# A change to a kernel

A Trainium2 kernel in raw Bass. Each change is traced through the code before it is run; then its result is given, and at the end why.

## The inputs

From the reference program:

~~~python
kernel_name = 'mk_flamingo_gated_d4_seqx_r8_b9ae39'
~~~

The reference program's inputs, by name, type and shape:

~~~text
x: float32 [8, 56, 128]
ctx_1024: float32 [8, 1500, 128]
mask_BxS2_ff1: float32 [8, 1500]
mask_BxS2_bk0: bool [8, 1500]
g_xattn: float32 [4]
g_ffn: float32 [4]
L0_xattn_wq: float32 [128, 128]
L0_xattn_wk: float32 [128, 128]
L0_xattn_wv: float32 [128, 128]
L0_xattn_ln_gamma: float32 [128]
L0_xattn_ln_beta: float32 [128]
L0_xattn_dense_w: float32 [128, 128]
L0_xattn_dense_b: float32 [128]
L0_ffn_w_gate: float32 [512, 128]
L0_ffn_w_up: float32 [512, 128]
L0_ffn_w_down: float32 [128, 512]
L1_xattn_q_w: float32 [128, 128]
L1_xattn_q_b: float32 [128]
L1_xattn_k_w: float32 [128, 128]
L1_xattn_k_b: float32 [128]
L1_xattn_v_w: float32 [128, 128]
L1_xattn_v_b: float32 [128]
L1_xattn_o_w: float32 [128, 128]
L1_xattn_o_b: float32 [128]
L1_ffn_router_w: float32 [16, 128]
L1_ffn_gate_up_w: float32 [16, 128, 256]
L1_ffn_down_w: float32 [16, 128, 128]
L1_ffn_shared_gate_w: float32 [256, 128]
L1_ffn_shared_up_w: float32 [256, 128]
L1_ffn_shared_down_w: float32 [128, 256]
L2_xattn_ln_x_w: float32 [128]
L2_xattn_ln_x_b: float32 [128]
L2_xattn_ln_l_w: float32 [128]
L2_xattn_ln_l_b: float32 [128]
L2_xattn_Wq: float32 [128, 512]
L2_xattn_Wkv: float32 [128, 1024]
L2_xattn_q_scale: float32 [64]
L2_xattn_k_scale: float32 [64]
L2_xattn_Wo: float32 [512, 128]
L2_xattn_ln_o_w: float32 [128]
L2_xattn_ln_o_b: float32 [128]
L2_ffn_w1: float32 [512, 128]
L2_ffn_b1: float32 [512]
L2_ffn_w2: float32 [128, 512]
L2_ffn_b2: float32 [128]
L2_ffn_gamma: float32 [128]
L2_ffn_beta: float32 [128]
L3_xattn_Wv: float32 [128, 128]
L3_xattn_Wk: float32 [128, 128]
L3_xattn_Wq: float32 [128, 128]
L3_xattn_Wo: float32 [128, 128]
L3_xattn_bo: float32 [128]
L3_ffn_gate_w: float32 [8, 128]
L3_ffn_gate_up_w: float32 [8, 1024, 128]
L3_ffn_down_w: float32 [8, 128, 512]
~~~

## The kernel

This version passes the check below. Parts that the changes do not touch are left out, as marked.

~~~python
from contextlib import ExitStack, contextmanager
import numpy as np
import concourse.bass as bass
from concourse import mybir
F32 = mybir.dt.float32
F16 = mybir.dt.float16
BF16 = mybir.dt.bfloat16
U8 = mybir.dt.uint8
ALU = mybir.AluOpType
ACT = mybir.ActivationFunctionType
AX = mybir.AxisListType
D = 128
B = 8
S = 56
N = B * S
NT = 4
TT = N // NT
# ... lines 18 to 21 left out
H16, HD16 = 16, 8
# ... lines 23 to 31 left out
for _name, _n in (("ident", D), ("blk", D), ("causal", S), ("cosq", N), ("sinq", N), ("cosk", N), ("sink", N),
                  ("rot", D), ("mean", D), ("hmask", 16), ("numA", 3 * D), ("denA", 3 * D),
# ... lines 34 to 37 left out
def constants():
# ... lines 39 to 43 left out
    put("ident", np.eye(D))
    put("blk", f[:, None] // HD16 == f[None, :] // HD16)
    causal = np.where(np.arange(S)[None, :] > np.arange(64)[:, None], NEG, 0.0)
    put("causal", np.concatenate([causal, causal]))
    half = HD16 // 2
# ... lines 49 to 52 left out
    put("sink", sin)
    put("cosq", cos * np.float32(HD16 ** -0.5))
    put("sinq", sin * np.float32(HD16 ** -0.5))
    rot = np.zeros((D, D))
    for i in f:
        if i % HD16 < half:
            rot[i + half, i] = -1.0
        else:
            rot[i - half, i] = 1.0
    put("rot", rot)
    put("mean", np.ones((D, D)))
    put("hmask", f[:, None] // HD16 == np.arange(16)[None, :])
    num_a, den_a = np.zeros((D, 3, D)), np.zeros((D, 3, D))
    num_b, den_b = np.zeros((D, 2, D)), np.zeros((D, 2, D))
    for g in range(4):
        for h in range(3):
            for d in range(HD16):
                num_a[32 * g + 8 * h + d, h, (3 * g + h) * 8 + d] = 1.0
                den_a[32 * g + 24, h, (3 * g + h) * 8 + d] = 1.0
    for g in range(2):
        for h in range(2):
            for d in range(HD16):
                num_b[32 * g + 8 * h + d, h, (12 + 2 * g + h) * 8 + d] = 1.0
                den_b[32 * g + 16, h, (12 + 2 * g + h) * 8 + d] = 1.0
    put("numA", num_a)
    put("denA", den_a)
    put("numB", num_b)
    put("denB", den_b)
    put("rank", np.tile(16.0 - np.arange(16), (D, 1)))
    put("gmask", f[:, None] // 32 == np.arange(4)[None, :])
    sel = np.zeros((D, 2, 4, D), np.float16)
    for g in range(4):
        for hh in range(4):
            for d in range(HD16):
                src = (4 * g + hh) * 8 + d
                sel[src, 0, g, 32 * hh + 8 + d] = 1.0
                sel[src, 0, g, 32 * hh + 16 + d] = 1.0
                sel[src, 1, g, 32 * hh + 24 + d] = 1.0
    pad = np.zeros((2, 8, C), np.float16)
    pad[0] = 1.0
    return c, sel, pad
A_LOADS = 8
N_LOADS = 14
# ... lines 96 to 105 stand in the diff
class Chain:
    def __init__(self, eng, sem):
        self.eng, self.sem, self.n, self.turns = eng, sem, 0, None
    def step(self, ins):
        ins.then_inc(self.sem, 1)
        self.n += 1
    def sync(self):
        self.eng.wait_ge(self.sem, self.n if self.turns is None else self.turns + self.n)
    def link(self, ins):
        self.step(ins)
        self.sync()
    @contextmanager
    def loop(self, i, per_turn, turns):
        before = self.n
        self.turns = i * per_turn
        yield
        assert self.n - before == per_turn, self.n - before
        self.turns = None
        self.n = before + per_turn * turns
class Count:
    def __init__(self, eng, sem):
        self.eng, self.sem, self.n = eng, sem, 0
    def next(self, k=1):
        self.n += k
        self.eng.wait_ge(self.sem, self.n)
def a_uses(b):
    return 0 if isinstance(b, int) and b == 0 else 21 * b - 12
def build(nc, io, out):
    ctx = ExitStack()
    with ctx:
        def sb(name, shape, dt=F32):
            return ctx.enter_context(nc.sbuf_tensor(name, shape, dt))[tuple(slice(0, n) for n in shape)]
        def sem(name):
            return ctx.enter_context(nc.semaphore(name))
# ... lines 140 to 143 left out
        d_att = nc.dram_tensor("d_att", (B, H16, S, HD16), F32).ap()
# ... lines 145 to 147 left out
        ps = ctx.enter_context(nc.psum_tensor("ps", [128, 8, 512], F32))
        cst = sb("cst", [D, CST_N])
        sel = sb("sel", [D, 2, 4, D], F16)
        vec = sb("vec", [D, len(V128), D])
# ... lines 152 to 180 left out
        def cs(name, rows=D):
            a, b = CST[name]
            return cst[0:rows, a:b]
        ident = cs("ident")
        def spread(name, rows=TT, n=NT):
            return vec[0:rows, V128.index(name), :].unsqueeze(1).broadcast_to([rows, n, D])
# ... lines 187 to 224 left out
        xT3 = carve([D, N])
# ... lines 226 to 242 left out
        kvt = carve([D, B, D])
# ... lines 244 to 246 left out
        c56 = carve([TT, NT, D])
        c56T = carve([D, N])
        k1T = carve([D, N])
        q1T = carve([D, N + 8])
        v1 = carve([S, B, H16, HD16 + 1])
        w_l1 = carve([D, 4, D])
        w_col1 = carve([D, 2])
# ... lines 254 to 296 left out
        at[0] = core_end
        h3 = [carve([D, 4, N]) for _ in range(2)]
        ld_c = [sem(f"context_loaded{i}") for i in range(2)]
        ld_a, ld_w = sem("first_weights_loaded"), sem("weights_loaded")
        a_ready, v3_ones = sem("first_weights_ready"), sem("l3_value_blocks_set")
        ld_x = sem("x_loaded")
        st = [sem(f"context_results_stored{i}") for i in range(2)]
        a_full, a_free = sem("act_banks_full"), sem("act_banks_free")
        d_full, d_free = sem("dve_banks_full"), sem("dve_banks_free")
        v3_free = sem("value_banks_free")
        wsum_in, wsum = sem("weight_sums_ready"), sem("weight_sums_summed")
        w_ready = sem("weights_ready")
        c_var, c_sd = sem("context_variance"), sem("context_deviation")
        c_hat, c_lned = sem("context_normalised"), sem("context_affine")
        l0_var, l0_sd = sem("l0_variance"), sem("l0_deviation")
        l0_kn, l0_kaff = sem("l0_keys_normalised"), sem("l0_keys_affine")
        l0_w, l0_rhs = sem("l0_value_weights"), sem("l0_rhs_ready")
        l0_kp = sem("l0_kprime_ready")
        k_hi_ready, cln_hi = sem("l3_k_hi_ready"), sem("context_hi_ready")
        qt_hi = sem("l2_queries_hi_ready")
        sq_used = sem("l2_squares_used")
        acc_full, acc_used = sem("kv_sums_full"), sem("kv_sums_used")
        rn_sq, rn_sd = sem("l2_key_squares"), sem("l2_key_norms")
        dve_s, pool_s, act_s = sem("dve_steps"), sem("pool_steps"), sem("act_steps")
        pe_passed = sem("tensor_waits_passed")
        operand, product = sem("operand_ready"), sem("product_ready")
        to_act, from_act = sem("act_input_ready"), sem("act_output_ready")
        ln_var, ln_rstd = sem("variance_ready"), sem("rstd_ready")
        ctx_done = sem("context_pass_done")
# ... lines 326 to 331 stand in the diff
        l1_o, l1_on, l1_ot = sem("l1_out"), sem("l1_out_normalised"), sem("l1_out_transposed")
        l1_done = sem("l1_pair_done")
        ex_ld = [sem(f"expert_loaded{i}") for i in range(2)]
        ex_gu, ex_act, ex_h = sem("expert_gate_up"), sem("expert_activated"), sem("expert_hidden")
        ex_dn, ex_w, ex_acc = sem("expert_down"), sem("expert_weighted"), sem("expert_added")
        ld_m = sem("layer_weights_loaded")
        st_m = sem("latents_stored")
        l2_ld = [sem(f"l2_loaded{i}") for i in range(2)]
        l2_s, l2_sc, l2_p, l2_pv = sem("l2_sim"), sem("l2_scaled"), sem("l2_probs"), sem("l2_pv_tile")
        l2_m = sem("l2_joined_matrices")
        ld_rn = sem("latent_key_norms_loaded")
        l2_zero = sem("l2_queries_zeroed")
        l2_on, l2_t, l2_done = sem("l2_out_normalised"), sem("l2_out_transposed"), sem("l2_batch_done")
        l3_ld = [[sem(f"l3_keys_loaded{i}_{u}") for u in range(3)] for i in range(2)]
        l3_ldv = [sem(f"l3_values_loaded{i}") for i in range(2)]
        l3_pad = sem("l3_pad_loaded")
        l3_q, l3_mx, l3_mxd = sem("l3_queries_ready"), sem("l3_max_sim"), sem("l3_max_done")
        l3_dg, l3_sh, l3_row = sem("l3_maxima_ready"), sem("l3_maxima_turned"), sem("l3_shift_rows_ready")
        l3_s, l3_p, l3_pv, l3_o = sem("l3_sim"), sem("l3_probs"), sem("l3_pv_tile"), sem("l3_out_copied")
        st_out = sem("out_stored")
        lat_ready, l3_free, out_ready = sem("latents_ready"), sem("l2_memory_free"), sem("out_ready")
        block = ctx.enter_context(nc.Block())
        def batch(t, b):
            names = "abcd"[:len(t.shape) - 2]
            return t[bass.ds(b, 1)].rearrange("o p " + " ".join(names) + " -> (o p) " + " ".join(names))
        k3_in = d_k3.rearrange("n g e (s d) c -> n s (g e) d c", s=3)
        @block.sync
        def _(sp):
            def load_context(b, p):
# ... lines 361 to 365 left out
            first = [(ident, io["cst"][:, 0:D]), (w_l0[:, 0, :], io["L0_wk"]), (w_l0[:, 1, :], io["L0_wv"]),
                     (w_k3, io["L3_wkT"]), (w_v3, io["L3_wvT"]),
                     (em, io["mask"].rearrange("b (p j) -> p b j", j=KT)), (w_k2, io["L2_wk"]),
                     (vec[:, 0:n_first, :], io["vec"][0:n_first].unsqueeze(0).broadcast_to([D, n_first, D]))]
            for dst, src in first:
                sp.dma_start(dst, src).then_inc(ld_a, 16)
            load_context(1, 1)
            rest = [(wraw, io["wquant"]), (cst[:, D:CST_N], io["cst"][:, D:CST_N]),
                    (vec[:, n_first:, :], io["vec"][n_first:].unsqueeze(0)
                     .broadcast_to([D, len(V128) - n_first, D])),
                    (sel, io["sel"]), (kmask, io["kmask"].rearrange("b (p j) -> p b j", j=KT)),
                    (w_q0, io["L0_wq"]), (w_d0, io["L0_wd"]), (w_r3, io["L3_router"]), (w_q3, io["L3_wqT"]),
                    (w_o3, io["L3_woT"]), (qks, io["qks"].unsqueeze(0).broadcast_to([D, 2, HD8])),
                    (b1v, io["b1"].unsqueeze(0).broadcast_to([D, FF])),
                    (gates, io["gates"].unsqueeze(0).broadcast_to([D, 8])),
                    (x, io["x"].rearrange("(t p) d -> p t d", p=TT))]
            for dst, src in rest:
                sp.dma_start(dst, src).then_inc(ld_w, 16)
# ... lines 384 to 404 left out
            for e in range(2):
                sp.dma_start(c56[S * e:S * e + S], io["ctx"].rearrange("(t e) s d -> e s t d", e=2)[e, 0:S])\
                    .then_inc(l1_ld, 16)
            sp.dma_start(w_l1, io["L1_w"]).then_inc(l1_ld, 16)
            sp.dma_start(w_col1, io["L1_cols"]).then_inc(l1_ld, 16)
            sp.dma_start(w_r1, io["L1_router"]).then_inc(l1_ld, 16)
            for dst, name in ((w_kT2, "L2_wkT"), (w_vT2, "L2_wvT"), (w_o2, "L2_wo"), (w_q2, "L2_wq"),
                              (qk_col, "qk_cols")):
                sp.dma_start(dst, io[name]).then_inc(ld_m, 16)
# ... lines 414 to 417 left out
            sp.wait_ge(l0_att, 1)
            sp.dma_start(d_att.rearrange("b h n e -> n (b h) e"), at0.rearrange("n b (h e) -> n (b h) e", h=H16))\
# ... lines 420 to 442 left out
            sp.wait_ge(ln_rstd, RSTD["latent_k"])
# ... lines 444 to 463 left out
            for p in range(2):
                for hh in range(4):
                    sp.dma_start(kst[p][32 * hh:32 * hh + 8],
                                 io["pad"][min(hh, 1)].unsqueeze(1).broadcast_to([8, 4, C])).then_inc(l3_pad, 16)
# ... lines 468 to 492 left out
        def _(pe):
            op = Count(pe, operand)
            def transposes(src, k):
                for t in range(NT):
                    last = pe.transpose(ps[0:D, k, TT * t:TT * t + TT], src[:, t, :], ident[0:TT, 0:TT])
                last.then_inc(product, 1)
            def by_tokens(srcT, w, k, cols=D):
# ... lines 500 to 502 left out
                mm.then_inc(product, 1)
# ... lines 504 to 523 left out
            def context(b, p, loads, first=False):
# ... lines 525 to 533 left out
                for u in range(3):
                    k = bank_a(b, u)
                    for j in range(4):
                        mm = pe.transpose(ps[0:D, k, KP * j:KP * j + KP], c_in[p][:, 4 * u + j, :],
                                          ident[0:KP, 0:KP])
# ... lines 539 to 559 left out
                                       start=True, stop=True)
                    mm.then_inc(d_full, 1)
                if first:
                    pe.wait_ge(wsum_in, 1)
                    pe.matmul(ps[0:D, 7, 0:5], cs("mean"), mw, start=True, stop=True).then_inc(wsum, 1)
                else:
                    l2_keys(b, 1 - p, 9)
                pe.wait_ge(c_lned, b + 1)
                for u in range(3):
                    k = bank_d(6 + u)
                    for j in range(4):
                        mm = pe.transpose(ps[0:D, k, KP * j:KP * j + KP], cln[p][:, 4 * u + j, :],
                                          ident[0:KP, 0:KP])
                    mm.then_inc(d_full, 1)
            context(0, 0, 1, first=True)
            with pe.Fori(0, B // 2 - 1) as i:
                context(2 * i + 1, 1, i + 1)
                context(2 * i + 2, 0, i + 2)
            context(B - 1, 1, B // 2)
            l0_sums(B - 1, 1)
            l2_keys(B, 1, 0)
            op.next()
            for b in range(B):
                mm = pe.transpose(ps[0:D, b // 4, D * (b % 4):D * (b % 4) + D], kv_all[:, b, 0:D], ident)
            mm.then_inc(product, 1)
            op.next()
            for b in range(B):
                mm = pe.matmul(ps[0:D, 2 + b // 4, D * (b % 4):D * (b % 4) + D], kvt[:, b, :], w_l0[:, 1, :],
                               start=True, stop=True)
# ... lines 589 to 596 stand in the diff
            for b in range(B):
                pe.matmul(ps[0:S, 6 + b // 4, D * (b % 4):D * (b % 4) + D], xT[:, S * b:S * b + S], kvm[:, b, :],
                          start=True, stop=True)
# ... lines 600 to 616 stand in the diff
            by_tokens(xT2, w_d0[:, :], 0)
            def quantised_ffn(first, n_first, second):
                op.next()
                zps = ps[0:D, 0, 0:256].bitcast(BF16)
                for t in range(NT):
                    mm = pe.transpose(zps[:, TT * t:TT * t + TT], zq[:, t, :], ident_h[0:TT, 0:TT])
                mm.then_inc(product, 1)
                op.next()
                for t in range(NT):
                    for m in range(n_first):
                        mm = pe.matmul(ps[0:TT, t + 4 * m, :], zqT[:, TT * t:TT * t + TT], wquant[:, first + m, :],
                                       start=True, stop=True)
                mm.then_inc(product, 1)
                op.next()
                for c in range(4):
                    hps = ps[0:D, c // 2, 256 * (c % 2):256 * (c % 2) + 256].bitcast(BF16)
                    for t in range(NT):
                        mm = pe.transpose(hps[:, TT * t:TT * t + TT], hq[:, t, D * c:D * c + D],
                                          ident_h[0:TT, 0:TT])
                mm.then_inc(product, 1)
                op.next()
                for t in range(NT):
                    for c in range(4):
                        mm = pe.matmul(ps[0:TT, 2, D * t:D * t + D], hqT[:, c, TT * t:TT * t + TT],
                                       wquant[:, second, D * c:D * c + D], start=(c == 0), stop=(c == 3))
                mm.then_inc(product, 1)
            pe.wait_ge(w_ready, 1)
            quantised_ffn(0, 2, 2)
            op.next()
            transposes(z, 0)
            op.next()
            pe.matmul(ps[0:D, 1, 0:N], w_l1[:, 0, :], xT, start=True, stop=True).then_inc(product, 1)
            op.next()
            pe.matmul(ps[0:D, 2, 0:N], cs("rot"), q1T[:, 0:N], start=True, stop=True).then_inc(product, 1)
            op.next()
            def scores1(i):
                pe.wait_ge(l1_kq, i + 1)
                if i:
                    pe.wait_ge(l1_sr, i)
                for e in range(2):
                    at = (2 * i + e) * S
                    for half in range(2):
                        mm = pe.matmul(ps[64 * e:64 * e + 64, half, 0:8 * S], q1T[:, at:at + 64],
                                       kblk[i % 2][:, e, 8 * half:8 * half + 8, :].rearrange("p h s -> p (h s)"),
                                       start=True, stop=True)
                mm.then_inc(l1_s, 1)
            def turn_probs1(i):
                pe.wait_ge(l1_p, i + 1)
                for h in range(16):
                    mm = pe.transpose(ps[0:S, 2 + h // 4, D * (h % 4):D * (h % 4) + D], pr1[i % 2][:, h, :], ident)
# ... lines 667 to 672 stand in the diff
                    for h in range(16):
                        mm = pe.matmul(ps[64 * e:64 * e + 64, 6, 9 * h:9 * h + 9], pT1[:, h, 64 * e:64 * e + 64],
                                       v1[:, 2 * i + e, h, :], start=True, stop=True)
                mm.then_inc(l1_o, 1)
            def turn_out1(i):
                pe.wait_ge(l1_on, i + 1)
                if i:
                    pe.wait_ge(l1_done, i)
                pe.transpose(ps[0:D, 7, 0:D], o1, ident).then_inc(l1_ot, 1)
            scores1(0)
            for i in range(1, NT + 1):
                if i < NT:
                    scores1(i)
                if i > 1:
                    turn_out1(i - 2)
                turn_probs1(i - 1)
                out1(i - 1)
            turn_out1(NT - 1)
            pe.wait_ge(l1_done, NT)
            by_tokens(xT2, w_l1[:, 3, :], 0)
            pe.wait_ge(ld_m, 5 * 16)
            for h in range(H8):
                r, c = 64 * (h % 2), h // 2
                mm = pe.matmul(ps[0:D, 6 + h % 2, D * c:D * c + D], w_vT2[r:r + 64, c, :], w_o2[r:r + 64, c, :],
                               start=True, stop=True)
            mm.then_inc(l2_m, 1)
            op.next()
            transposes(z, 0)
            op.next()
# ... lines 702 to 711 left out
            def expert1(turn, s, more=True):
# ... lines 713 to 718 left out
                for t in range(NT):
                    mm = pe.matmul(ps[0:TT, 6 + s % 2, D * t:D * t + D],
                                   (xT2, xT3)[s % 2][:, TT * t:TT * t + TT], w1(s % G1, s // G1 % 2, 2),
# ... lines 722 to 733 left out
            for w in (w_q2, w_k2):
                for t in range(NT):
                    mm = pe.matmul(ps[0:TT, t if w is w_q2 else 4 + t, :], xT[:, TT * t:TT * t + TT], w,
                                   start=True, stop=True)
                    if w is w_q2 or t == NT - 1:
                        mm.then_inc(product, 1)
            op.next()
            for c in range(4):
                for t in range(NT):
                    mm = pe.transpose(ps[0:D, c, TT * t:TT * t + TT], big[:, t, D * c:D * c + D],
                                      ident[0:TT, 0:TT])
            mm.then_inc(product, 1)
            op.next()
            for h in range(H8):
                mm = pe.matmul(ps[0:D, (4 + h) % 8, 0:N], w_kT2[:, h // 2, :], qT2[:, h, :], start=True, stop=True)
                if h % 4 == 3:
                    mm.then_inc(product, 1)
# ... lines 751 to 761 left out
            def pv2(b, p, t):
                rows = KP if t < KT else S
                pe.wait_ge(l2_p, (KT + 1) * b + t + 3)
                for c in range(4):
                    dst = ps[0:TT, 4 + 2 * p, 129 * c:129 * c + 129] if c < 3 else ps[0:TT, 5 + 2 * p, 0:129]
                    mm = pe.matmul(dst, pexp[(t + p) % 2][0:rows, TT * c:TT * c + TT], cln_s[p][0:rows, t, :],
                                   start=(t == 0 and c in (0, 3)), stop=(t == KT), skip_group_check=True)
                mm.then_inc(l2_pv, 1)
            def turn2(b):
                pe.wait_ge(l2_on, b)
                pe.wait_ge(l2_done, b)
                for c in range(4):
                    mm = pe.transpose(ps[0:D, 2, TT * c:TT * c + TT], onrm[:, c, :], ident[0:TT, 0:TT])
# ... lines 775 to 796 left out
            mm.then_inc(product, 1)
# ... lines 798 to 801 left out
            pe.matmul(ps[0:D, 1, 0:N], w_q3[:, :], xT, start=True, stop=True).then_inc(product, 1)
# ... lines 803 to 806 left out
            mm.then_inc(product, 1)
# ... lines 808 to 816 left out
            def turn_maxima(bn):
                pe.wait_ge(l3_dg, bn + 1)
                pe.transpose(ps[0:8, MAX_BANKS[0], 0:TT], m3, ident[0:TT, 0:TT]).then_inc(l3_sh, 1)
# ... lines 820 to 868 left out
            for k, names in enumerate((("numA", "numB"), ("denA", "denB"))):
                parts = [(cs(names[0])[:, D * h:D * h + D], oA[:, :, h, :]) for h in range(3)]
                parts += [(cs(names[1], 64)[:, D * h:D * h + D], oB[:, :, h, :]) for h in range(2)]
# ... lines 872 to 874 left out
            mm.then_inc(product, 1)
# ... lines 876 to 908 left out
        def _(act):
# ... lines 910 to 925 left out
            def context(b, p, loads, first=False, more=True):
                for u in range(3):
                    k = bank_a(b, u)
                    act.copy(cT[p][:, 4 * u:4 * u + 4, :].rearrange("p j n -> p (j n)"), ps[0:D, k, 0:4 * KP])\
# ... lines 930 to 933 left out
                for u in range(3):
                    act.wait_ge(d_full, 9 * b + u + 1)
                    act.copy(k_hi[p][:, 500 * u:500 * u + 500], ps[0:D, 3 + u, 0:500]).then_inc(k_hi_ready, 1)
                act.wait_ge(l0_kn, b + 1)
                for u in range(6):
# ... lines 939 to 942 left out
                    act.copy(kraw[:, 2 * u:2 * u + 2, :], src[:, :, 0, :]).then_inc(a_free, 1)
                if first:
                    act.wait_ge(v3_ones, 4)
                for u in range(3):
                    act.wait_ge(d_full, 9 * b + 3 + u + 1)
                    src = ps[0:KP, 3 + u, :].rearrange("p (j n) -> p j n", j=4)
                    dst = v3[p][:, 4 * u:4 * u + 4, :]
                    act.copy(dst[:, :, 0:128].rearrange("p j (g c) -> p j g c", c=32)[:, :, :, 0:24],
                             src[:, :, 0:96].rearrange("p j (g c) -> p j g c", c=24))
                    act.copy(dst[:, :, 128:192].rearrange("p j (g c) -> p j g c", c=32)[:, :, :, 0:16],
                             src[:, :, 96:128].rearrange("p j (g c) -> p j g c", c=16))\
                        .then_inc(v3_free, 1)
                def deviations():
                    if more:
                        deviation(b + 1)
                    act.wait_ge(l0_var, b + 1)
                    act.activation(sm[:, 8, :], sm[:, 7, :], ACT.Sqrt).then_inc(l0_sd, 1)
                if first:
                    deviations()
                else:
                    l2_squares(b, 9, deviations)
                for u in range(3):
                    act.wait_ge(d_full, 9 * b + 6 + u + 1)
                    act.copy(clnT[p][:, 0, 500 * u:500 * u + 500], ps[0:D, 3 + u, 0:500]).then_inc(cln_hi, 1)
            context(0, 0, 1, first=True)
            with act.Fori(0, B // 2 - 1) as i:
                context(2 * i + 1, 1, i + 1)
                context(2 * i + 2, 0, i + 2)
            context(B - 1, 1, B // 2, more=False)
            l2_squares(B, 0)
            act.wait_ge(rn_sq, 1)
            rn_flat = rn[:, :, :, :].rearrange("p b t h -> p (b t h)")
# ... lines 975 to 980 stand in the diff
            def heads_joined1(i):
                act.wait_ge(l1_ot, i + 1)
                act.copy(xT2[:, 2 * i * S:2 * (i + 1) * S].rearrange("p (e s) -> p e s", e=2),
                         ps[0:D, 7, 0:D].rearrange("p (e s) -> p e s", e=2)[:, :, 0:S]).then_inc(l1_done, 1)
            for i in range(NT):
                act.wait_ge(l1_m, i + 1)
                if i > 1:
                    act.wait_ge(l1_t, i - 1)
                act.activation(pr1[i % 2], sc1[i % 2], ACT.Exp).then_inc(l1_p, 1)
                if i > 1:
                    heads_joined1(i - 2)
                act.wait_ge(l1_t, i + 1)
                if i:
                    act.wait_ge(l1_o, i)
                act.copy(pT1.rearrange("p (k h) n -> p k (h n)", k=4), ps[0:S, 2:6, :]).then_inc(l1_pt, 1)
            heads_joined1(NT - 2)
            heads_joined1(NT - 1)
            act.wait_ge(l2_m, 1)
            act.copy(m2.rearrange("p (c r) n -> p r c n", r=2),
                     ps[0:D, 6:8, :].rearrange("p r (c n) -> p r c n", c=4)).then_inc(l2_m, 1)
            def silu1(e, p):
                act.wait_ge(ex_gu, e + 1)
                act.activation(exs[p], ps[0:D, 2 + 2 * p, 0:N], ACT.Silu).then_inc(ex_act, 1)
            silu1(0, 0)
            silu1(1, 1)
            act.wait_ge(to_act, 1)
            act.activation(sm16[:, 6], sm16[:, 0], ACT.Sigmoid).then_inc(from_act, 1)
            with act.Fori(1, E1 // 2) as i:
                for p in range(2):
                    silu1(2 * i + p, p)
            for t in range(NT):
                act.wait_ge(product, PRODUCT["latent_q"] + t)
# ... lines 1013 to 1015 left out
            act.wait_ge(product, PRODUCT["latent_k"])
            for t in range(NT):
                act.activation(big3[:, t, :], ps[0:TT, 4 + t, :], ACT.Square).then_inc(from_act, 1)
            act.wait_ge(product, PRODUCT["latent_qT"])
            act.wait_ge(l2_zero, 1)
            act.copy(qT2[64:D, 1::2, :], ps[64:D, 0:4, 0:N]).then_inc(from_act, 1)
            for half in range(2):
                act.wait_ge(product, PRODUCT["queries2"] + half)
                for h in range(4 * half, 4 * half + 4):
                    act.copy(qtT[:, 0, h, :], ps[0:D, (4 + h) % 8, 0:N]).then_inc(qt_hi, 1)
            with act.Fori(0, B // 2) as i:
                for p in range(2):
                    b = 2 * i + p
                    for t in range(KT + 1):
# ... lines 1030 to 1033 left out
                        bias = kbias[:, bass.ds(b, 1), t] if t < KT else lbias[0:S, :]
                        act.activation(pexp[(t + p) % 2][0:rows], sscl[(t + p) % 2][0:rows], ACT.Exp, bias=bias)\
# ... lines 1036 to 1058 left out
        def _(pool):
# ... lines 1060 to 1071 left out
            with pool.Fori(0, B // 2) as i, ch.loop(i, 2 * 3, B // 2):
                for p in range(2):
# ... lines 1074 to 1076 left out
                    pool.tensor_tensor(cln[p], cln[p], spread("L2_xb", KP, KT), ALU.add).then_inc(c_lned, 1)
                    pool.wait_ge(l0_w, b + 1)
                    pool.wait_ge(acc_full, b + 1)
                    ch.step(pool.tensor_copy(rhs0[:, :, D:D + 1], em[:, bass.ds(b, 1), :].rearrange("p o j -> p (o j)")
                                             .unsqueeze(2)))
                    ch.step(pool.tensor_copy(rhs0[:, :, D + 1:D + 2], em2[:, bass.ds(b, 1), :]
                                             .rearrange("p o j -> p (o j)").unsqueeze(2)))
                    pool.tensor_tensor(rhs0[:, :, 0:D], c_in[p], sm[:, 11, 0:KT].unsqueeze(2)
                                       .broadcast_to([KP, KT, D]), ALU.mult).then_inc(l0_rhs, 1)
                    pool.wait_ge(l0_kn, b + 2)
                    pool.tensor_tensor(kn, kn, spread("L0_b", KP, KT), ALU.add).then_inc(l0_kaff, 1)
# ... lines 1088 to 1094 left out
            def key_blocks(i):
                for e in range(2):
                    at = (2 * i + e) * S
                    ins = pool.tensor_tensor(kblk[i % 2][:, e], k1T[:, at:at + S].unsqueeze(1)
                                             .broadcast_to([D, 16, S]), cs("hmask").unsqueeze(2)
                                             .broadcast_to([D, 16, S]), ALU.mult)
# ... lines 1101 to 1112 left out
            def add_expert(e, p):
                pool.wait_ge(ex_w, e + 3)
                pool.tensor_tensor(y2, y2, big[:, :, D * p:D * p + D], ALU.add).then_inc(ex_acc, 1)
# ... lines 1116 to 1131 left out
            with pool.Fori(0, B) as b:
                pool.tensor_tensor(qst3[:, bass.ds(b, 1)].rearrange("p o g h q -> p (o g) h q"),
                                   q3[:, :, bass.ds(b * S, S)].unsqueeze(2).broadcast_to([D, 4, 4, S]),
                                   gm4.unsqueeze(1).unsqueeze(3).broadcast_to([D, 4, 4, S]), ALU.mult)\
# ... lines 1136 to 1144 left out
        def _(dve):
            ch = Chain(dve, dve_s)
            product_in, act_in = Count(dve, product), Count(dve, from_act)
            rstd_in = Count(dve, ln_rstd)
            def tt(out, a, b, op):
                return dve.tensor_tensor(out, a, b, op)
            def over(col, shape):
                return col.unsqueeze(2).broadcast_to(shape)
            def signal(s, after=None):
                ch.sync()
                if after:
                    dve.wait_ge(operand, after)
                dve.nop().then_inc(s, 1)
            def layernorm(src, dst, eps, gain=None, bias=None):
# ... lines 1159 to 1164 left out
                dve.tensor_scalar(lnve, lnmv[:, :, 1], eps, None, ALU.add).then_inc(ln_var, 1)
                rstd_in.next()
                for t in range(NT):
                    ch.step(dve.tensor_scalar(dst[:, t, :], src[:, t, :], lnmv[:, t, 0:1], lnrs[:, t:t + 1],
                                              ALU.subtract, ALU.mult))
                ch.sync()
                if gain:
                    ch.link(tt(dst, dst, spread(gain), ALU.mult))
                    ch.link(tt(dst, dst, spread(bias), ALU.add))
            def residual(k, src):
                ch.link(dve.scalar_tensor_tensor(x[:, :, :], src, tg[0:TT, k:k + 1], x[:, :, :],
                                                 ALU.mult, ALU.add))
            def turned(dst, k):
                product_in.next()
                dve.tensor_copy(dst, ps[0:D, k, 0:N]).then_inc(operand, 1)
            def quantise(src, tmp, dst, scales):
# ... lines 1181 to 1187 left out
                for t in range(NT):
                    ch.step(dve.tensor_scalar(tmp[:, t, :], src[:, t, :], acol[:, 1, t:t + 1], MAGIC,
                                              ALU.mult, ALU.add))
                ch.sync()
                ch.link(dve.tensor_scalar(tmp, tmp, MAGIC, -128.0, ALU.subtract, ALU.max))
                dve.tensor_scalar(dst, tmp, 127.0, None, ALU.min).then_inc(operand, 1)
# ... lines 1194 to 1208 left out
            ch.link(dve.tensor_reduce(colv, w_l0, AX.X, ALU.add))
# ... lines 1210 to 1214 left out
            def scales_and_masks():
                dve.wait_ge(ld_w, N_LOADS * 16)
                dve.tensor_reduce(mw, wraw, AX.X, ALU.add, apply_absolute_value=True).then_inc(wsum_in, 1)
                ch.step(dve.tensor_copy(ident_h, ident))
                ch.step(dve.tensor_copy(gm4, cs("gmask")))
# ... lines 1220 to 1223 left out
                ch.link(dve.tensor_scalar(kbias, kbias, -1.0, -NEG, ALU.add, ALU.mult))
                ch.link(dve.tensor_scalar(kbias, kbias, lbias[0:KP, 0:1], None, ALU.add))
# ... lines 1226 to 1228 left out
                for m in range(5):
                    ch.step(dve.tensor_scalar(wraw[:, m, :], wraw[:, m, :], wscale[:, m:m + 1], MAGIC,
                                              ALU.mult, ALU.add))
# ... lines 1232 to 1238 left out
            def l2_norms(turn, first_use):
                for j in range(KT):
                    dve.wait_ge(a_free, a_uses(turn) + 3 + first_use + j + 1)
                    dve.tensor_reduce(rn[:, bass.ds(turn - 1, 1), j, :].rearrange("p o h -> p (o h)"),
                                      sqk[:, j % SQ, :].rearrange("p (h d) -> p h d", h=H8), AX.X, ALU.add)\
                        .then_inc(sq_used, 1)
            def statistics(b, p, loads):
# ... lines 1246 to 1250 left out
                ch.step(tt(sm[:, 0, 0:n], stat[:, :, 1], stat[:, :, 4], ALU.add))
                ch.step(tt(sm[:, 1, 0:n], stat[:, :, 1], stat[:, :, 4], ALU.subtract))
                ch.link(tt(sm[:, 2, 0:n], stat[:, :, 2], stat[:, :, 5], ALU.add))
                ch.step(dve.tensor_scalar(sm[:, 2, 0:n], sm[:, 2, 0:n], 1.0 / D, 1e-5, ALU.mult, ALU.add))
                ch.step(dve.tensor_scalar(sm[:, 3, 0:n], sm[:, 0, 0:n], 0.5, None, ALU.mult))
                ch.link(tt(sm[:, 1, 0:n], sm[:, 1, 0:n], sm[:, 1, 0:n], ALU.mult))
                dve.scalar_tensor_tensor(sm[:, 4, 0:n], sm[:, 1, 0:n], 0.25, sm[:, 2, 0:n],
                                         ALU.mult, ALU.add).then_inc(c_var, 1)
            def context(b, p, loads, first=False, more=True):
# ... lines 1260 to 1278 left out
                ch.link(dve.tensor_reduce(sm[:, 10, :].rearrange("p (j a) -> p j a", a=2), sq0, AX.X, ALU.add))
                dve.tensor_scalar(sm[:, 7, :], sm[:, 10, :], 1.0 / D, 1e-6, ALU.mult, ALU.add)\
# ... lines 1281 to 1297 left out
                dve.tensor_scalar(kpr, kn, 0.0, 1e-6, ALU.max, ALU.add).then_inc(l0_kp, 1)
# ... lines 1299 to 1312 left out
            rn_flat = rn[:, :, :, :].rearrange("p b t h -> p (b t h)")
            dve.tensor_scalar(rn_flat, rn_flat, 1e-24, None, ALU.max).then_inc(rn_sq, 1)
            dve.nop().then_inc(ctx_done, 1)
            dve.nop().then_inc(operand, 1)
            for p in range(2):
                dve.wait_ge(st[p], 96 * (B // 2 + 1))
            ch.link(dve.memset(nhalf, -0.5))
            layernorm(x, z, 1e-5)
            product_in.next()
            dve.tensor_copy(kvt.rearrange("p b n -> p (b n)"), ps[0:D, 0:2, :].rearrange("p k n -> p (k n)"))\
                .then_inc(operand, 1)
            signal(operand, after=OPERAND["kvt"])
            product_in.next()
            ch.link(tt(kvm, ps[0:D, 2:4, :].rearrange("p k (b n) -> p (k b) n", b=4), spread("L0_g", D, B), ALU.mult))
            for b in range(B):
                ch.step(dve.scalar_tensor_tensor(kvm[:, b, :], spread("L0_b", D, 1)[:, 0, :], kv_all[:, b, D + 1:D + 2],
                                                 kvm[:, b, :], ALU.mult, ALU.add))
            ch.sync()
            blk = cs("blk").unsqueeze(1).broadcast_to([D, B, D])
            ch.step(tt(kvm, kvm, blk, ALU.mult))
            ch.step(tt(ksm, cs("hmask").unsqueeze(1).broadcast_to([D, B, 16]),
                       kv_all[:, :, D:D + 1].broadcast_to([D, B, 16]), ALU.mult))
            turned(xT, 4)
            product_in.next()
            ch.link(dve.tensor_copy(y.rearrange("p t n -> p (t n)"), ps[0:TT, 5, :]))
            layernorm(y, y2, 1e-6, "L0_g", "L0_b")
            dve.tensor_scalar(y2, y2, 0.0, 1e-6, ALU.max, ALU.add).then_inc(operand, 1)
            turned(xT, 4)
            product_in.next()
            ch.link(dve.tensor_scalar(rd0, ps[0:S, 5, 0:D].rearrange("p (b h) -> p b h", b=B), 1e-6, None, ALU.add))
# ... lines 1343 to 1360 stand in the diff
            product_in.next()
            ch.link(tt(y, ps[0:TT, 0, :].rearrange("p (t n) -> p t n", t=NT), spread("L0_db"), ALU.add))
            layernorm(y, y, 1e-6, "L0_g", "L0_b")
            act_in.next()
            residual(0, y)
            layernorm(x, z, 1e-5)
            quantise(z, y, zq, ((2, 0), (3, 1)))
            product_in.next()
            dve.tensor_copy(zqT, ps[0:D, 0, 0:256].bitcast(BF16)[:, 0:N]).then_inc(operand, 1)
            product_in.next()
            for t in range(NT):
                act_in.next()
                ch.step(dve.scalar_tensor_tensor(big2[:, t, :], ps[0:TT, 4 + t, :], acol[:, 3, t:t + 1],
                                                 big[:, t, :], ALU.mult, ALU.mult))
            ch.sync()
            def down(scale_row, bias=None):
                for c in range(4):
                    if c == 0:
                        product_in.next()
                    ins = dve.tensor_copy(hqT[:, c, :], ps[0:D, c // 2, 256 * (c % 2):256 * (c % 2) + 256]
                                          .bitcast(BF16)[:, 0:N])
                    if c < 3:
                        ch.step(ins)
                ins.then_inc(operand, 1)
                product_in.next()
                for t in range(NT):
                    src = ps[0:TT, 2, D * t:D * t + D]
                    if bias:
                        ch.step(dve.scalar_tensor_tensor(y[:, t, :], src, acol[:, scale_row, t:t + 1],
                                                         spread(bias)[:, t, :], ALU.mult, ALU.add))
# ... lines 1391 to 1397 left out
            signal(operand)
            turned(xT, 0)
            product_in.next()
            q1 = q1T[:, 0:N]
            dve.tensor_scalar(q1, ps[0:D, 1, 0:N], w_col1[:, 0:1], None, ALU.add).then_inc(operand, 1)
            product_in.next()
            ch.step(tt(xT3, ps[0:D, 2, 0:N], cs("sinq"), ALU.mult))
            ch.link(tt(q1, q1, cs("cosq"), ALU.mult))
            tt(q1, q1, xT3, ALU.add).then_inc(operand, 1)
            def shift1(i):
# ... lines 1408 to 1411 left out
                tt(sc.rearrange("p (k h) s -> p k h s", k=2), ps[:, 0:2, 0:8 * S]
                   .rearrange("p k (h s) -> p k h s", h=8),
                   cs("causal").unsqueeze(1).unsqueeze(1).broadcast_to([D, 2, 8, S]), ALU.add).then_inc(l1_sr, 1)
# ... lines 1415 to 1417 left out
            def normalise1(i):
# ... lines 1419 to 1421 left out
                src = ps[:, 6, 0:H16 * (HD16 + 1)].rearrange("p (h d) -> p h d", h=H16)
                ch.link(dve.reciprocal(m1[:, 1, :], src[:, :, HD16]))
                tt(o1.rearrange("p (h d) -> p h d", h=H16), src[:, :, 0:HD16],
                   over(m1[:, 1, :], [D, H16, HD16]), ALU.mult).then_inc(l1_on, 1)
# ... lines 1426 to 1433 left out
            product_in.next()
            ch.link(tt(y, ps[0:TT, 0, :].rearrange("p (t n) -> p t n", t=NT), spread("L1_ob"), ALU.add))
            residual(1, y)
            def top2(v, n, low):
                rank = cs("rank", TT)[:, 0:n].unsqueeze(1).broadcast_to([TT, NT, n])
                for k in range(2):
# ... lines 1440 to 1445 left out
                    if k == 0:
                        ch.link(dve.scalar_tensor_tensor(v[:, 1], v[:, 3], low, src, ALU.mult, ALU.add))
                ch.link(tt(v[:, 5], v[:, 3], v[:, 4], ALU.add))
            layernorm(x, z, 1e-5)
            signal(operand)
            turned(xT, 0)
            product_in.next()
            dve.tensor_copy(sm16[:, 0], ps[0:TT, 1, 0:64].rearrange("p (t n) -> p t n", t=NT)).then_inc(to_act, 1)
            def hidden1(e, p):
                dve.wait_ge(ex_act, e + 1)
                tt((xT2, xT3)[p], ps[0:D, 3 + 2 * p, 0:N], exs[p], ALU.mult).then_inc(ex_h, 1)
            def weigh(e, p, weight, first):
                dve.wait_ge(ex_dn, first + e + 1)
                dve.wait_ge(ex_acc, first + e + 1)
                tt(big[:, :, D * p:D * p + D], ps[0:TT, 6 + p, :].rearrange("p (t n) -> p t n", t=NT),
                   weight.broadcast_to([TT, NT, D]), ALU.mult).then_inc(ex_w, 1)
# ... lines 1462 to 1487 left out
            dve.nop().then_inc(operand, 1)
            for p in range(2):
                ch.step(dve.memset(cln_s[p][:, :, D:D + 1], 1.0))
            product_in.next()
            dve.tensor_copy(xT, ps[0:D, 0, 0:N]).then_inc(operand, 1)
            dve.wait_ge(operand, OPERAND["latentsT"])
# ... lines 1494 to 1496 left out
            product_in.next(4)
            act_in.next(4)
            ch.link(dve.tensor_reduce(qss[:, 0, :], big2.rearrange("p t (h d) -> p (t h) d", h=H8), AX.X, ALU.add))
# ... lines 1500 to 1503 left out
            tt(bigf, ps[0:TT, 0:4, :].rearrange("p t (h d) -> p (t h) d", h=H8),
               over(qss[:, 2, :], [TT, NT * H8, HD8]), ALU.mult).then_inc(operand, 1)
            product_in.next(2)
# ... lines 1507 to 1509 left out
            signal(operand)
            for h in range(H8):
                if h % 4 == 0:
                    product_in.next()
                dve.wait_ge(qt_hi, h + 1)
                ch.step(tt(qtT[:, 1, h, :], ps[0:D, (4 + h) % 8, 0:N], qtT[:, 0, h, :], ALU.subtract))
            signal(operand)
# ... lines 1517 to 1539 left out
            def batch2(b, p, first=False):
                for t in range(KT + 1):
# ... lines 1542 to 1544 left out
                    if first and t == 1:
                        ch.link(dve.tensor_reduce(qss[:, 1, :], big3.rearrange("p t (h d) -> p (t h) d", h=H8),
                                                  AX.X, ALU.add))
# ... lines 1548 to 1560 left out
            product_in.next()
# ... lines 1562 to 1568 left out
            product_in.next()
            dve.tensor_copy(zqT, ps[0:D, 0, 0:256].bitcast(BF16)[:, 0:N]).then_inc(operand, 1)
            product_in.next()
            for t in range(NT):
                dve.scalar_tensor_tensor(big[:, t, :], ps[0:TT, t, :], acol[:, 2, t:t + 1], b1v[0:TT, :],
                                         ALU.mult, ALU.add).then_inc(to_act, 1)
# ... lines 1575 to 1579 left out
            signal(operand)
            turned(xT, 0)
            product_in.next()
            ch.link(dve.tensor_scalar(xT2, ps[0:D, 1, 0:N], float(D) ** -0.5, None, ALU.mult))
            ch.link(dve.tensor_copy(q_hi, xT2))
            tt(q_lo, xT2, q_hi, ALU.subtract).then_inc(operand, 1)
            product_in.next()
            ch.step(dve.tensor_copy(q3, ps[0:D, 0:4, 0:N]))
            signal(l3_free)
            def maxima(bn):
# ... lines 1590 to 1596 left out
                tt(qst3[0:8, bass.ds(bn, 1)].rearrange("p o g (a h) q -> p (o g a) (h q)", a=2),
                   ps[0:8, MAX_BANKS[0], 0:TT].unsqueeze(1).broadcast_to([8, 8, TT]),
                   over(ident[0:8, 0:8], [8, 8, TT]), ALU.mult).then_inc(l3_row, 1)
# ... lines 1600 to 1613 left out
            product_in.next()
            ch.link(dve.reciprocal(xT3, ps[0:D, 1, 0:N]))
            tt(xT2, ps[0:D, 0, 0:N], xT3, ALU.mult).then_inc(operand, 1)
            product_in.next()
            ch.link(tt(y, ps[0:TT, 2, :].rearrange("p (t n) -> p t n", t=NT), spread("L3_bo"), ALU.add))
            residual(3, y)
            layernorm(x, z, 1e-5)
            signal(operand)
            turned(xT, 0)
            product_in.next()
# ... lines 1624 to 1637 left out
            ch.link(dve.tensor_reduce(acol[:, 0, :], sm8[:, 5], AX.X, ALU.add))
# ... lines 1639 to 1648 left out
def kernel(**inputs):
# ... lines 1650 to 1660 left out
    io = {
# ... lines 1662 to 1665 left out
        "vec": np.stack([a[n] for n in (
# ... lines 1667 to 1710 left out
~~~

## The check

Each version is built for the chip and then run in the instruction-level simulator with its race detector on. The run must end, and the outputs must be finite and agree with the reference within bounds. A version can fail by a data race, a semaphore race, a deadlock, NaN or inf, wrong values, a read of memory that it has not written, or a refusal by the build. The simulator fills memory that was never written with NaN and refuses most reads of bytes that still belong to an earlier tile.

## Change 1, to the kernel above

~~~diff
--- before.py
+++ after.py
@@ -96,10 +96,10 @@
 L1_LOADS = 5
 SQ = 6
 G1 = 3
-PRODUCT = {"ffn0_in": 13, "latent_q": 23, "latent_k": 27, "latent_qT": 28, "queries2": 29}
+PRODUCT = {"ffn0_in": 10, "latent_q": 20, "latent_k": 24, "latent_qT": 25, "queries2": 26}
 RSTD = {"latent_k": 9}
 MAX_BANKS = (4, 5, 7)
-OPERAND = {"kvt": 2, "latentsT": 21}
+OPERAND = {"kvt": 2, "latentsT": 19}
 V128 = ["L0_g", "L0_b", "L2_xw", "L2_xb", "L0_db", "L1_vb", "L1_ob", "L2_lw", "L2_lb", "L2_ow", "L2_ob",
         "L2f_b2", "L2f_g", "L2f_be", "L3_bo"]
 V64 = ["qs", "ks"]
@@ -326,6 +326,7 @@
         l0_att = sem("l0_attention_ready")
         l0_st, l0_ld = sem("l0_attention_stored"), sem("l0_attention_loaded")
         l1_ld = sem("l1_loaded")
+        l1_kv, l1_ak = sem("l1_keys_values_products"), sem("l1_keys_values_copied")
         l1_k, l1_sr = sem("l1_keys_ready"), sem("l1_scores_read")
         l1_kq, l1_s, l1_m = sem("l1_key_blocks"), sem("l1_scores"), sem("l1_shifted")
         l1_p, l1_t, l1_pt = sem("l1_probs"), sem("l1_probs_transposed"), sem("l1_probsT_ready")
@@ -589,8 +590,14 @@
             mm.then_inc(product, 1)
             op.next()
             transposes(z, 4)
+            pe.wait_ge(l1_ld, L1_LOADS * 16)
+            for t in range(NT):
+                last = pe.transpose(ps[0:D, 0, TT * t:TT * t + TT], c56[:, t, :], ident[0:TT, 0:TT])
+            last.then_inc(l1_kv, 1)
             op.next()
             by_tokens(xT, w_q0[:, :], 5)
+            pe.wait_ge(l1_ak, 1)
+            pe.matmul(ps[0:D, 1, 0:N], w_l1[:, 1, :], c56T, start=True, stop=True).then_inc(l1_kv, 1)
             op.next()
             transposes(y2, 4)
             op.next()
@@ -600,17 +607,13 @@
                 mm = pe.matmul(ps[0:S, 5, 16 * b:16 * b + 16], xT[:, S * b:S * b + S], ksm[:, b, :],
                                start=True, stop=True)
             mm.then_inc(product, 1)
-            pe.wait_ge(l1_ld, L1_LOADS * 16)
-            transposes(c56, 0)
-            op.next()
-            pe.matmul(ps[0:D, 1, 0:N], w_l1[:, 1, :], c56T, start=True, stop=True).then_inc(product, 1)
-            op.next()
-            pe.matmul(ps[0:D, 2, 0:N], cs("rot"), k1T, start=True, stop=True)
-            pe.wait_ge(l0_att, 1)
+            pe.wait_ge(l1_ak, 2)
+            pe.matmul(ps[0:D, 0, 0:N], cs("rot"), k1T, start=True, stop=True).then_inc(l1_kv, 1)
             for b in range(B):
-                mm = pe.matmul(ps[0:S, 6 + b // 4, D * (b % 4):D * (b % 4) + D], c56T[:, S * b:S * b + S],
-                               w_l1[:, 2, :], start=True, stop=True)
-            mm.then_inc(product, 1)
+                dst = ps[0:S, 2 + b // 4, D * (b % 4):D * (b % 4) + D]
+                pe.matmul(dst, c56T[:, S * b:S * b + S], w_l1[:, 2, :], start=True, stop=False)
+                mm = pe.matmul(dst, cs("mean", 1)[:, 0:S], vec[0:1, V128.index("L1_vb"), :], start=False, stop=True)
+            mm.then_inc(l1_kv, 1)
             pe.wait_ge(l0_ld, 16)
             transposes(y2, 4)
             op.next()
@@ -667,6 +670,8 @@
                 mm.then_inc(l1_t, 1)
             def out1(i):
                 pe.wait_ge(l1_pt, i + 1)
+                if i == 0:
+                    pe.wait_ge(l1_ak, 3)
                 if i:
                     pe.wait_ge(l1_on, i)
                 for e in range(2):
@@ -975,6 +980,13 @@
             act.activation(rn_flat, rn_flat, ACT.Sqrt).then_inc(rn_sd, 1)
             act.wait_ge(ld_w, N_LOADS * 16)
             act.activation(tg[:, :], gates[:, :], ACT.Tanh).then_inc(from_act, 1)
+            act.wait_ge(l1_kv, 1)
+            act.copy(c56T, ps[0:D, 0, 0:N]).then_inc(l1_ak, 1)
+            act.wait_ge(l1_kv, 2)
+            act.activation(k1T, ps[0:D, 1, 0:N], ACT.Identity, bias=w_col1[:, 1:2]).then_inc(l1_ak, 1)
+            act.wait_ge(l1_kv, 4)
+            act.copy(v1[:, :, :, 0:HD16], ps[0:S, 2:4, :].rearrange("p k (b h d) -> p (k b) h d", b=4, h=H16))\
+                .then_inc(l1_ak, 1)
             act.wait_ge(product, PRODUCT["ffn0_in"])
             for t in range(NT):
                 act.activation(big[:, t, :], ps[0:TT, t, :], ACT.Silu, scale=acol[:, 2, t:t + 1]).then_inc(from_act, 1)
@@ -1343,18 +1355,10 @@
             ch.link(dve.reciprocal(rd0, rd0))
             tt(at0.rearrange("p b (h e) -> p (b h) e", h=16), ps[0:S, 6:8, :].rearrange("p k (h e) -> p (k h) e", e=8),
                over(rd0.rearrange("p b h -> p (b h)"), [S, D, 8]), ALU.mult).then_inc(l0_att, 1)
-            turned(c56T, 0)
-            product_in.next()
-            dve.tensor_scalar(k1T, ps[0:D, 1, 0:N], w_col1[:, 1:2], None, ALU.add).then_inc(operand, 1)
-            product_in.next()
-            ch.step(tt(xT3, ps[0:D, 2, 0:N], cs("sink"), ALU.mult))
+            dve.wait_ge(l1_kv, 3)
+            ch.step(tt(xT3, ps[0:D, 0, 0:N], cs("sink"), ALU.mult))
             ch.link(tt(k1T, k1T, cs("cosk"), ALU.mult))
             tt(k1T, k1T, xT3, ALU.add).then_inc(l1_k, 1)
-            for k in range(2):
-                ch.step(tt(v1[:, 4 * k:4 * k + 4, :, 0:HD16],
-                           ps[0:S, 6 + k, :].rearrange("p (b h d) -> p b h d", b=4, h=H16),
-                           vec[0:S, V128.index("L1_vb"), :].rearrange("p (h d) -> p h d", h=H16).unsqueeze(1)
-                           .broadcast_to([S, 4, H16, HD16]), ALU.add))
             ch.step(dve.memset(v1[:, :, :, HD16:HD16 + 1], 1.0))
             ch.step(dve.memset(q1T[:, N:N + 8], 0.0))
             turned(xT2, 4)
~~~

### Trace

1. Hunks in order.
- Constants: every `PRODUCT` entry drops by 3, `OPERAND["latentsT"]` by 2.
- Semaphores `l1_kv` (tensor engine to readers) and `l1_ak` (scalar engine back) are new.
- PE hunk 1: the `c56` transposes move up into bank 0, after `transposes(z, 4)`. The key matmul moves up into bank 1, after `by_tokens(xT, w_q0[:, :], 5)`.
- PE hunk 2: `rot` goes to bank 0 (was 2). Values go to banks 2 and 3 (were 6 and 7), with a K=1 bias matmul. Two `op.next()` and `pe.wait_ge(l0_att, 1)` go.
- PE hunk 3: `out1(0)` waits `l1_ak` 3.
- ACT: three new instructions write `c56T`, `k1T` and `v1`, between the Tanh and the first SiLU loop.
- DVE: the `c56T` copy, the `k1T` bias-add and the `v1` adds go. A wait `l1_kv >= 3` is added and bank 0 is read.

2. Do the counts balance? The removed PE instructions carried three `product` increments (`transposes`, the key matmul, the value group), so 13→10, 23→20, 27→24, 28→25 and 29→26 agree. DVE lost three `product_in` turns: the one inside `turned`, and two explicit ones. It lost two `operand` increments, against two removed `op.next()`, so 21→19 agrees. `"kvt": 2` precedes the change and stays.

3. `l1_kv` by hand: `c56` transposes 1, key matmul 2, `rot` 3, last bias matmul 4. All come from one engine, and the Trainium skill's TensorE page says matmuls complete in program order. `l1_ak`: 1 after `c56T`, 2 after `k1T`, 3 after `v1`, all from ACT. PE waits for 1 before reading `c56T` and 2 before reading `k1T`. No cycle shows: ACT needs 1 before giving 1, 2 before giving 2, 4 before giving 3, and PE's 4 needs only `l1_ak` 2. DVE's wait for 3 needs nothing that DVE does after it.

4. Is bank 0 or 1 free when the `c56` transposes and key matmul arrive? DVE's `kvt` copy reads `ps[0:D, 0:2, :]` and raises `operand` to 2. The third `op.next()` sits just ahead of `transposes(z, 4)`, so that read is over. The second write to bank 0, `rot`, follows `l1_ak >= 2`, hence follows the ACT copy out of bank 0. Settled.

5. Banks 2 and 3 before the values: DVE's `kvm` product reads them under `ch.link`, then `turned(xT, 4)` raises `operand`. PE consumes that before `by_tokens(xT, w_q0[:, :], 5)`, earlier than the value matmuls.

6. Dropping the `l0_att` wait: banks 6 and 7 are read by the `at0` product. PE no longer writes values there, and the next write to them is in `quantised_ffn`, behind `l0_ld >= 16`, which the reload of the stored attention provides. The removed wait has no remaining use here.

7. New operands. The bias matmul has a one-partition stationary `cs("mean", 1)[:, 0:S]` ([1, 56], made from `np.ones`) and a one-partition moving row of 128, giving [56, 128]. It adds `L1_vb` to each row. Each group opens `start=True` and closes before the next group in the bank, so clearing bits harms no open sum. ACT's `Identity` with a [128, 1] bias is an affine activation. The `v1` copy has 56 × 8 × 16 × 8 on both sides, from PSUM, which ACT may read.

8. SBUF reuse: `k1T` is written by ACT, read by `rot`, then rewritten by DVE after `l1_kv >= 3`, so PE's read is complete. DVE's `memset` of column 8 of `v1` and ACT's write of columns 0:8 touch different bytes. `out1(0)` waits for the ACT part. The carve lines for some neighbours and SP's waits ahead of the `c56` loads are left out.

9. Bank 0 afterwards: `by_tokens(xT2, w_d0[:, :], 0)` follows the `op.next()` answered by `turned(xT2, 4)`. DVE issues that after `ch.link(tt(k1T, k1T, cs("cosk")...))`, whose sync covers the bank 0 read.

10. Who next writes banks 2 and 3, and does it follow ACT's `v1` read? `quantised_ffn(0, 2, 2)` writes `ps[0:TT, t + 4 * m, :]` with t 0..3 and m 0..1: t=2 gives bank 2, t=3 gives bank 3, partitions 0..111. ACT reads `ps[0:S, 2:4, :]`, partitions 0..55. These overlap in bytes.

11. Candidate orderings for that pair. PE's waits between the value group and those matmuls are `l0_ld`, several `op.next()` and `w_ready`. None is `l1_ak >= 3`; its only waiter is `out1(0)`, far later. The `operand` increments come from DVE, which waits for `l1_kv >= 3`, not for ACT's copy. Its `act_in.next()` before `residual(0, y)` is the first `from_act`, raised by the Tanh, which ACT issues before the new instructions. The next four belong to the SiLUs, after the matmuls in question.

12. Could `ln_rstd` carry the order indirectly? ACT's printed stream between the Tanh and the SiLU loop holds only the three new instructions, so no rstd comes from ACT there. No other semaphore is raised by ACT after the copy and before the SiLU. `w_ready` cannot carry it either: ACT raises nothing but `l1_ak` in that stretch. ACT's wait on `product` 10 delays the SiLU, not PE's writes.

13. Before the change DVE read banks 6 and 7 itself, and its later `operand` increments carried that read's completion to PE. Moving the read to ACT dropped that path, and `l1_ak` 3 returns only at `out1(0)`. The PSUM page of the Trainium skill says a TensorE write and a ScalarE read on one bank and quadrant must be kept apart by semaphores. A long DVE chain may keep them apart in time, but no wait does.

14. The remaining places close as in steps 2 to 9. The fault is an unordered pair: ACT's read of banks 2 and 3 for `v1` against the first FFN's writes to them. A detector that asks for a semaphore path would be expected to report it on every schedule, even where timing leaves the numbers right. The forecast is a data race.

Verdict before the run: it fails with a data race (chance of passing: 9 in 100).

### Result

The version failed with a data race.

~~~text
PsumBankConflict: PSUM bank conflict (core 0): PE WRITE(ps) and the earlier Activation READ(ps) both use PSUM bank 2, partitions 0-31, and nothing orders them: the earlier instruction is Activation instruction #333 and engine PE is only synchronized with Activation instructions through #332.
Prior Instruction I-4509 : ACT TensorCopy wait:S[l1_keys_values_products]>=4 out=[dt.float32@arena_set+17704:[[35100, 56], [9, 128], [1, 8]]] in=[dt.float32@ps_set+1024:[[4096, 56], [1, 1024]]]  update:S[l1_keys_values_copied]++1
Current Instruction I-1428 :  PE Matmult out=[dt.float32@ps_set+1024:[[4096, 112], [1, 512]]] in=[dt.bfloat16@wquant_set:[[2560, 128], [1, 512]], dt.bfloat16@arena_set+18784:[[70200, 128], [1, 112]]] start_tensor_calc=True stop_tensor_calc=True tile_size=(128, 128) tile_position=(0, 0) 
~~~

## Trying a fix

Step 13, prepared by steps 10 to 12, found this: ACT I-4509 is the `v1` copy reading bank 2, and PE I-1428 is the first `quantised_ffn` matmul there. A repair can make PE observe `l1_ak` 3 before that call; the wait in `out1(0)` comes too late.

~~~diff
--- before.py
+++ after.py
@@ -645,4 +645,5 @@
                 mm.then_inc(product, 1)
             pe.wait_ge(w_ready, 1)
+            pe.wait_ge(l1_ak, 3)
             quantised_ffn(0, 2, 2)
             op.next()
~~~

The third `l1_ak` increment completes with the `v1` copy, so PE writes banks 2 and 3 only after that read. ACT needs only `l1_kv` 4, which PE raises earlier, so no cycle arises and no count changes. The wait in `out1(0)` becomes redundant but harmless. The main risk is a second fault behind the first, likely an arena overlap in the left-out carve lines or a value deviation; nothing printed shows one. Chance of passing: 87 in 100.

The patched version passed the check.

The run confirms that the order PE lacked was the one from the `v1` copy; the patched version was not run on a chip. The patch cures the fault and keeps the whole change. It gives up the overlap of that copy with the first `quantised_ffn`, including its opening transposes, which write bank 0. No second fault showed.

## Why change 1 failed

The PSUM page of the Trainium skill asks for a semaphore guard by bank × quadrant between engines, and says that a collision raises an error and spoils reads. Nothing in the code forbids the overlap on a chip. Before the change DVE made these reads itself, and its later `operand` increments told PE that they were done. Whether the long DVE chain would keep the two apart in time was not run.

The trace in hindsight. Steps 10 to 13 decided it: the overlap of the banks, then the search for any path from `l1_ak` 3 to PE before `out1(0)`. The recounts in steps 2 and 3 agree with the code.

Step 11 takes the Tanh as the first `from_act`, which rests partly on left-out lines. The message settles the doubt that matters, since it shows no path from the copy to PE. The carve neighbours in step 8 stay open in the trace; the passing run of the patched version reports no fault there.

To carry over. When a PSUM evacuation moves to another engine, find the next writer of each bank and quadrant it reads and check that a chain of waits, direct or through other engines, leads from the completion of the new read to that writer. A wait placed only at the consumer of the copied data can come too late.
